# A change to a kernel

A Trainium2 kernel in raw Bass. Each change is traced through the code before it is run; then its result is given, and at the end why.

## The inputs

From the reference program:

~~~python
kernel_name = 'mk_macaron_d1_jaxref_r4_378d84'
~~~

The reference program's inputs, by name, type and shape:

~~~text
L0_attn_x: float32 [4, 1024, 256]
L0_attn_log_dt: float32 [256]
L0_attn_log_A_real: float32 [256, 32]
L0_attn_A_imag: float32 [256, 32]
L0_attn_C_real: float32 [256, 32]
L0_attn_C_imag: float32 [256, 32]
L0_attn_W: float32 [256, 256]
L0_attn_b: float32 [256]
L0_ffn_w1_w: float32 [1024, 256]
L0_ffn_w1_s: float32 [1024]
L0_ffn_w2_w: float32 [1024, 256]
L0_ffn_w2_s: float32 [1024]
L0_ffn_h1_w: float32 [1024, 1024]
L0_ffn_h1_s: float32 [1024]
L0_ffn_h2_w: float32 [1024, 1024]
L0_ffn_h2_s: float32 [1024]
L0_ffn_w3_w: float32 [256, 1024]
L0_ffn_w3_s: float32 [256]
~~~

## The kernel

This version passes the check below. Parts that the changes do not touch are left out, as marked.

~~~python
# ... lines 1 to 3 stand in the diff
from concourse import mybir
P = 128
D = 256
HID = 1024
KH = HID // P
B = 4
L = 1024
NB = L // P
NT = B * NB
CH = 512
TPC = CH // P
NC = B * L // CH
PASSES = 2 * NC
# ... lines 17 to 21 left out
F16 = mybir.dt.float16
# ... lines 23 to 26 left out
E0, E1, E2 = 10, 7, 8
EQ = 12
EX, ED, EI, EY, EG, EW = 10, 12, 18, 0, 6, 10
EP, EK, EC = 12, 9, 12
# ... lines 31 to 83 left out
    rows = np.arange(P)[:, None] < 64
# ... lines 85 to 89 left out
H1, H2, REST = 0, 8, 16
MIXED = [("u", 0), ("u", 1), ("u", 2), ("u", 3), ("d", 0), ("u", 4), ("u", 5), ("d", 1), ("u", 6), ("u", 7)]
UPS = [REST + n for n, (what, _) in enumerate(MIXED) if what == "u"]
DOWNS = [REST + n for n, (what, _) in enumerate(MIXED) if what == "d"]
MIXED_GATES = [sum(what == "u" for what, _ in MIXED[:n + 1]) - 1 for n in range(len(MIXED))]
USES = [(what, m, l) for what, m in MIXED for l in range(2 if what == "u" else 1)]
# ... lines 96 to 99 left out
POOL_CASTS = (1, 3, 5, 7, 9)
ACT_CASTS = (0, 2, 4, 6, 8, 10)
def T(i, s):
    return KH + SLOTS * i + s
# ... lines 104 to 109 left out
FIRST = 5
# ... lines 111 to 129 left out
ROUNDS = (range(0, 3), range(3, 4))
RC = 16
FACTORS_HIGH_AT, FACTORS_LOW_AT = T(1, 20), T(1, 23)
# ... lines 133 to 139 stand in the diff
        self.slot = slot
class Strand:
    def __init__(self, steps):
        self.steps, self.at, self.owed, self.over = steps, 0, 0.0, False
    def run(self, slot, time=None):
# ... lines 145 to 156 left out
    def wait_ge(self, sem, n):
        if n > self.seen.get(id(sem), 0):
            self.seen[id(sem)] = n
            self.e.wait_ge(sem, n)
class Chain:
    def __init__(self, e, w, sem):
        self.e, self.w, self.sem, self.n = e, w, sem, 0
# ... lines 164 to 167 left out
    def after(self, n=None):
# ... lines 169 to 178 left out
    def two(self, o, a, f, g, op0, op1):
        self.after()
        return self.done(self.e.tensor_scalar(o, a, f, g, op0, op1))
# ... lines 182 to 210 left out
def build_program(nc, x, w12, wh, w3, sc, s3, bias, wt, ks, cst, cst16, out):
    with ExitStack() as ctx:
        def sb(name, shape, dt=F32):
            return ctx.enter_context(nc.sbuf_tensor(name, shape, dt))
        def sem(name):
            return ctx.enter_context(nc.semaphore(name))
        wall = sb("wall", [P, 22528], F16)
        W12 = wall[:, 0:4096].rearrange("p (h l k n) -> p h l k n", h=2, l=2, k=2)
        WH = wall[:, 4096:20480].rearrange("p (l q k n) -> p l q k n", l=2, q=4, k=KH)
        W3 = wall[:, 20480:22528].rearrange("p (k n) -> p k n", k=KH)
        hab = sb("hab", [P, 2, KH, 2, CH], F16)
        h0 = sb("h0", [P, 2, 2, CH], F16)
        xr = sb("xr", [P, NT, D])
        xnp = sb("xnp", [P, TPC, D])
        sil = sb("sil", [P, 2, CH])
        ht = sb("ht", [P, 3, CH])
        g3 = sb("g3", [P, 3, NB, D])
        arena = sb("arena", [P, 10880])
# ... lines 229 to 234 left out
        scf = sb("scf", [P, 4, KH])
# ... lines 236 to 239 left out
        half = sb("half", [P, TPC])
        bad = sb("bad", [P, 12])
        los = sb("los", [P, N_SPLITS])
        one = sb("one", [P, 1])
        one2 = sb("one2", [P, 1])
# ... lines 245 to 250 stand in the diff
        dft16 = cs[:, C_DA:C_WC].bitcast(F16)
        inv16 = dft16[:, 6 * P:8 * P].rearrange("p (q h n) -> p q h n", q=2, h=2)
        win16 = cs[:, C_WC:C_END].bitcast(F16).rearrange("p (h n) -> p h n", h=2)
        w16 = wts[:, :, :].rearrange("p k n -> p (k n)").bitcast(F16).rearrange("p (h k n) -> p h k n", h=2, k=2)
# ... lines 255 to 269 left out
        s_ = [small[:, 448 + 64 * i:512 + 64 * i] for i in range(9)]
# ... lines 271 to 290 left out
        y16 = [pair16(arena[:, 6144 + 1024 * i:6144 + 1024 * (i + 1)]) for i in range(2)]
        yl_flat, yr_flat = arena[:, 4096:5120], arena[:, 5120:6144]
        yodd = arena[:, 5120:5632]
# ... lines 294 to 299 stand in the diff
        pieces += [(wh[:, 2048 * i:2048 * (i + 1)], wall[:, 4096 + 2048 * i:4096 + 2048 * (i + 1)]) for i in range(8)]
        pieces += [(w3, wall[:, 20480:22528])]
        def stage_of(i):
            k = i % STAGES
            return kt.rearrange("p j d -> p (j d)") if k == 3 else stage[:, 2048 * k:2048 * (k + 1)]
        s_x = [sem(f"s_x{i}") for i in range(NC)]
        s_x0a, s_cst, s_scl, s_ks, s_s3, s_bb, s_wt, s_dft = (sem(f"s_{n}") for n in (
            "x0a", "cst", "scl", "ks", "s3", "bb", "wt", "dft"))
        s_w0 = [sem(f"s_w0{i}") for i in range(2)]
        s_st = [sem(f"s_st{i}") for i in range(STAGES)]
        s_again = [sem(f"s_again{i}") for i in range(2)]
        s_out = [sem(f"s_out{i}") for i in range(NC)]
        s_cast, s_castp, s_cast2, s_same = sem("s_cast"), sem("s_castp"), sem("s_cast2"), sem("s_same")
        s_square, s_cube = sem("s_square"), sem("s_cube")
        s_up, s_hid, s_down = sem("s_up"), sem("s_hid"), sem("s_down")
        s_silu, s_gate, s_gelu, s_hi, s_lo = (sem(f"s_{n}") for n in ("silu", "gate", "gelu", "hi", "lo"))
        s_y, s_xup, s_sc, s_init = sem("s_y"), sem("s_xup"), sem("s_sc"), sem("s_init")
        s_ln, s_lnc, s_rs, s_rsc = sem("s_ln"), sem("s_lnc"), sem("s_rs"), sem("s_rsc")
        s_halved = sem("s_halved")
        s_nrm, s_phi, s_plo, s_t0 = sem("s_nrm"), sem("s_phi"), sem("s_plo"), sem("s_t0")
        s_tr = sem("s_tr")
        s_dve, s_pool = sem("s_dve"), sem("s_pool")
        s_ed, s_sin, s_half = sem("s_ed"), sem("s_sin"), sem("s_half")
        s_xn, s_xhi, s_yhi, s_ghi = sem("s_xn"), sem("s_xhi"), sem("s_yhi"), sem("s_ghi")
        s_pm, s_rnd, s_kt = ([sem(f"s_{n}{e}") for e in range(2)] for n in ("pm", "rnd", "kt"))
        s_spec, s_gd, s_xd, s_xf, s_inv, s_cg, s_proj = (sem(f"s_{n}") for n in (
# ... lines 326 to 331 stand in the diff
            return 3 * KH * i + KH * l + m
        def bank_use(i, what, n=0):
            if what == "up":
                return 34 * i - 2 + USES.index(("u", n // 2, n % 2)) if i else n
            if what == "hid":
                return 16 + 34 * i + n
            return 34 * i + 32 + (USES.index(("d", n, 0)) if i + 1 < PASSES else n)
        def bank_free(n):
            if n < 16:
                return (s_gate if n % 2 else s_silu), n // 2 + 1
            i, s = divmod(n - 16, 34)
            if s < 16:
                return s_lo, tile(i, 1, s) + 1
            what, m, l = USES[s - 16] if i + 1 < PASSES else ("d", s - 16, 0)
            if what == "u":
                return (s_gate if l else s_silu), KH * (i + 1) + m + 1
            return s_xup, 2 * i + m + 1
        def source(p):
            i, s = divmod(p, 3 * KH)
            return ht[:, (KH * i + s) % 3, :] if s < KH else psf[bank_use(i, "hid", s - KH) % MAIN][:, :]
# ... lines 352 to 357 stand in the diff
            return 16 * (i // STAGES + (i % STAGES > 0))
        def cast_of(p):
            return (s_castp, POOL_CASTS.index(p) + 1) if p in POOL_CASTS else (s_cast, ACT_CASTS.index(p) + 1)
        mark, pmark = {}, {}
# ... lines 362 to 477 left out
        def dve_program(e):
# ... lines 479 to 484 left out
            def split_low(p):
                l, m = p // KH % 3, p % KH
                w.wait_ge(s_hi, p + 1)
                e.scalar_tensor_tensor(
                    out=hab[:, buffer(p), m, 1, :], in0=source(p), scalar=2.0 ** E2 if l else 1.0,
                    in1=hab[:, buffer(p), m, 0, :], op0=ALU.mult, op1=ALU.subtract,
                    accum_out=los[:, p:p + 1]).then_inc(s_lo, 1)
            def gate(i, m):
                p = tile(i, 0, m)
# ... lines 494 to 509 stand in the diff
                w.wait_ge(s_y, at + 1)
                if i < NC:
                    w.wait_ge(s_x[i], 16)
                else:
                    w.wait_ge(s_dve, mark["x2", (i - NC) // 2][1])
                e.tensor_tensor(rows, rows, v, ALU.add).then_inc(s_xup, 1)
            def sums(i):
                c, rows = i % NC, rows_of(i)
                for t in range(TPC):
# ... lines 519 to 522 left out
                    else:
                        w.wait_ge(s_dve, mark["x2", c // 2][1])
# ... lines 525 to 701 left out
            def bias_rows(b):
                rows = xr[:, NB * b:NB * (b + 1), :]
# ... lines 704 to 722 left out
            def fixed(i, s):
                time, t = 0, now["slot"]
# ... lines 725 to 728 left out
                if t == KH - 1:
                    w.wait_ge(s_s3, 16)
                    e.tensor_scalar(s3b[:, :], s3b[:, :], 0.5 * 2.0 ** -E2, None, ALU.mult).then_inc(s_sc, 1)
                if t == PROJECTION_AT + 2:
# ... lines 733 to 735 left out
                    time += 700
                if t == TAPS_LOW_AT:
                    time += taps_low()
# ... lines 739 to 744 stand in the diff
                        time += conv_sums((u + 2) // 2, part)
                if 0 <= u + 1 < 2 * B:
                    if s == XFOLD_AT:
# ... lines 748 to 766 left out
                if 0 <= i < PASSES - 1:
                    at_sums, _, at_low = norm_slots(i)
# ... lines 769 to 774 left out
            def slot(i, s):
                now["slot"] = T(i, s)
                quota = (0 if s < 0 else TAPS_BESIDE[s] if i < FIRST - 1 else BESIDE[s]) - fixed(i, s)
                strand.run(now["slot"], quota)
            e.memset(one[:, :], 1.0).then_inc(s_init, 1)
            e.memset(hab[:, 1, 0, 0, :], 0.0).then_inc(s_init, 1)
# ... lines 781 to 783 left out
            for n, e2 in enumerate((-E0, E1 - E0, -E1, -E2)):
                e.tensor_scalar(scf[:, n, :], scr[:, n, :], 2.0 ** e2, None, ALU.mult).then_inc(s_sc, 1)
# ... lines 786 to 788 left out
            for m in range(KH):
                gate(0, m)
                if m:
                    split_low(tile(0, 0, m - 1))
                if m + 1 == KH:
# ... lines 794 to 803 stand in the diff
                            gate(i + 1, m)
                        last = tile(i + 1, 0, MIXED_GATES[n]) - (what == "u" and m + 1 < KH)
                        while behind <= last:
                            split_low(behind)
                            behind += 1
                        if what == "d":
                            down(i, m)
# ... lines 811 to 817 stand in the diff
                    e.tensor_scalar(los[:, :], los[:, :], 1e30, None, ALU.is_lt).then_inc(s_fl, 1)
                    w.wait_ge(s_fl, 2)
                    e.reduce_sum(tot[:, 0:1], los[:, :], AXX).then_inc(s_fl, 1)
                    e.reduce_sum(tot[:, 1:2], bad[:, 0:WEIGHT_PIECES], AXX).then_inc(s_fl, 1)
                    w.wait_ge(s_fl, 4)
                    e.tensor_tensor(tot[:, 0:1], tot[:, 0:1], tot[:, 1:2], ALU.subtract).then_inc(s_fl, 1)
                    for g in range(len(groups(i))):
# ... lines 825 to 831 stand in the diff
            ch = Chain(e, w, s_pool)
            now = {"slot": 0}
            def scales_of(i):
# ... lines 835 to 841 left out
                e.tensor_tensor(r, r, half[:, :], ALU.pow).then_inc(s_rs, 1)
# ... lines 843 to 875 left out
            def first_products(u):
# ... lines 877 to 879 left out
                w.wait_ge(s_dve, mark["xlo", u][1])
                if u:
                    w.wait_ge(s_dve, mark["y", u - 1][1])
                    w.wait_ge(s_inv, 2 * u)
                ch.done(e.tensor_tensor(xf[:, 0], xf[:, 1], xf[:, 2], ALU.add))
                yield 2600
                ch.after()
                total = ch.done(e.tensor_tensor(
# ... lines 888 to 895 stand in the diff
                        tv, xf[:, 0, 0:NB - j], g3[:, 0, j, ds].unsqueeze(1).to_broadcast([P, NB - j, P]), ALU.mult))
                    yield 300 + 2.3 * P * (NB - j)
                    ch.after(k)
                    add = e.tensor_tensor(acc[:, 0, j:NB], acc[:, 0, j:NB], tv, ALU.add)
                    if j + 1 == NB:
                        add.then_inc(s_c0, 1)
# ... lines 902 to 932 left out
            for i in range(PASSES):
                for s in range(SLOTS):
                    now["slot"] = T(i, s)
                    if 0 < i < PASSES - 1 and s == norm_slots(i)[0]:
                        scales_of(i + 1)
                    b = (i - FIRST + 1) // 2
# ... lines 939 to 944 stand in the diff
            def cast_first():
                w.wait_ge(s_w0[0], 16)
                e.activation(W12[:, 0, 0, :, 0:D], first_w[:, 0, :, 0:D], ACT.Copy).then_inc(s_cast, 1)
            def cast(p):
                w.wait_ge(s_st[p % STAGES], st_count(p))
                e.activation(pieces[p][1], stage_of(p), ACT.Copy).then_inc(s_cast, 1)
            def silu(i, m):
                n = KH * i + m
# ... lines 953 to 960 stand in the diff
                if l:
                    w.wait_ge(s_gelu, 2 * KH * i + s - KH + 1)
                else:
                    w.wait_ge(s_gate, KH * i + m + 1)
                e.activation(hab[:, buffer(p), m, 0, :], source(p), ACT.Copy,
                             scale=2.0 ** E2 if l else 1.0).then_inc(s_hi, 1)
            def gelu(i, s):
                l, m = divmod(s, KH)
                bank = source(tile(i, 1, s))
                w.wait_ge(s_hid, 2 * KH * i + s + 1)
                e.activation(bank, bank, ACT.Gelu, scale=scf[:, 2 + l, m:m + 1]).then_inc(s_gelu, 1)
            def high_first(k):
                w.wait_ge(s_t0, k + 1)
                e.activation(h0[:, k, 0, :], pss[k][:, :], ACT.Copy, scale=2.0 ** E0).then_inc(s_phi, 1)
            def norm(i, k):
# ... lines 976 to 978 left out
                rows = xr[:, TPC * (i % NC):TPC * (i % NC + 1), :]
# ... lines 980 to 985 left out
            def tables():
# ... lines 987 to 993 left out
                for q in range(2):
                    e.activation(pb[:, 2 * q, :], pj[q].rearrange("p d h j -> p (d h j)"), ACT.Copy,
                                 scale=2.0 ** EP).then_inc(s_half, 1)
# ... lines 997 to 1077 left out
            def slot(i, s):
                t = T(i, s)
                for p, at in CAST_AT.items():
                    if t == at:
                        cast(p)
                if t == PROJECTION_AT:
                    w.wait_ge(s_wt, 16)
                    e.activation(w16[:, 0].rearrange("p k n -> p (k n)"), wt_raw, ACT.Copy,
                                 scale=2.0 ** EW).then_inc(s_half, 1)
                if s >= 0 and i + 1 < PASSES:
                    for k in range(2):
                        if s == norm_slots(i)[1][k]:
                            norm(i + 1, k)
                for strand in strands:
                    strand.run(t)
                if t == TAPS_HIGH_AT:
                    taps_high()
                if t + 2 in SAME_AT[P_WH:P_W3]:
                    square(SAME_AT.index(t + 2))
                if t in SPECTRUM_COPY_AT:
                    spectrum(SPECTRUM_COPY_AT.index(t))
                u = i - FIRST
                if 0 <= u + 1 < 2 * B:
                    for part in range(2):
                        if s == XN_AT[part]:
                            x_normed(u + 1, part)
                    if s == XHIGH_AT:
                        x_high(u + 1)
                    for n in range(4):
                        if s == XOUT_AT[n]:
                            x_out(u + 1, n)
                if 0 <= u < 2 * B:
                    if s == YHIGH_AT:
                        y_high(u)
                    for half in range(2):
                        if s == YODD_AT[half]:
                            y_odd(u, half)
                        if s == GELU_AT[half]:
                            gelu_high(u, half)
# ... lines 1117 to 1122 left out
            for m in range(KH):
                silu(0, m)
                if m:
                    split_high(tile(0, 0, m - 1))
                if m + 1 == KH:
# ... lines 1128 to 1138 stand in the diff
                            silu(i + 1, m)
                        last = tile(i + 1, 0, MIXED_GATES[n]) - (what == "u" and m + 1 < KH)
                        while behind <= last:
                            split_high(behind)
# ... lines 1143 to 1145 left out
        def pe_program(e):
            w = Waits(e)
            side_free = [None] * 3
            def main(n):
                if n >= MAIN:
                    w.wait_ge(*bank_free(n - MAIN))
                return psf[n % MAIN]
            def side(k, sem, count):
                if side_free[k]:
                    w.wait_ge(*side_free[k])
                side_free[k] = sem, count
                return pss[k]
            def first_rows():
                w.wait_ge(s_cst, 16)
                banks = [side(k, s_plo, k + 1) for k in range(2)]
                for t in range(TPC):
                    w.wait_ge(s_nrm, t + 1)
                    for k in range(2):
# ... lines 1164 to 1174 stand in the diff
                        w.wait_ge(s_cast2, 1)
                    for k in range(2):
                        for part in range(2):
                            if i:
                                w.wait_ge(s_tr, 32 * i)
                            else:
                                w.wait_ge(s_plo if part else s_phi, k + 1)
# ... lines 1182 to 1184 left out
            def hidden(i, l, m, bank, ks):
                ms = slice(P * (m % 2), P * (m % 2 + 1))
                w.wait_ge(*cast_of(P_WH + 4 * l + m // 2))
                for k in ks:
                    p = tile(i, l, k)
                    w.wait_ge(s_lo, p + 1)
                    for part in range(2):
                        ins = e.matmul(bank[:, :], WH[:, l, m // 2, k, ms], hab[:, buffer(p), k, part, :],
# ... lines 1193 to 1198 stand in the diff
                    p = tile(i, 2, k)
                    w.wait_ge(s_lo, p + 1)
                    for part in range(2):
                        ins = e.matmul(bank[:, half:half + D], hab[:, buffer(p), k, part, P * t:P * (t + 1)],
                                       W3[:, k, :], start=(k == 0 and part == 0), stop=(k == KH - 1 and part == 1))
                    if k == KH - 1 and count:
                        ins.then_inc(s_down, 1)
            def rounds(r):
                marks, done = ((pmark, s_pool), (mark, s_dve))[r]
                for n in range(2 * len(ROUNDS[r])):
# ... lines 1209 to 1212 left out
                    bank = side(r, s_kt[r], 4 * (n + 1))
                    for d in range(0, 8, 2):
                        at = 8 * (n % 2) + d
# ... lines 1216 to 1220 left out
            def spectrum(q):
                w.wait_ge(s_dft, 16)
                w.wait_ge(s_dve, mark["k16"][1])
                bank = side(q % 2, s_gd, 2 * q + 1)
# ... lines 1225 to 1232 left out
                bank = side(2, s_gd, 2 * q + 2)
# ... lines 1234 to 1254 left out
            def projection(b, pair):
                w.wait_ge(s_dve, mark["w"][1])
                w.wait_ge(s_dve, mark["glo", 2 * b + 1, 1][1])
                bank = side(pair % 3, s_dve, mark["residual", b, pair][1])
# ... lines 1259 to 1264 left out
            def slot(i, s):
                for strand in strands:
                    strand.run(T(i, s))
                u = i - FIRST
                for n in range(4):
                    if T(i, s) == SPECTRUM_AT[n]:
                        spectrum(n)
                    if 0 <= u + 1 < 2 * B and s == XDFT_AT[n]:
                        x_transform(u + 1, n)
                    if u % 2 == 0 and 0 <= u // 2 - 1 < B and s == PROJECT_AT[n]:
                        projection(u // 2 - 1, n)
                for half in range(2):
                    if 0 <= u < 2 * B and s == INVERSE_AT[half]:
                        inverse(u, half)
            w.wait_ge(s_init, 2)
            for _ in range(WARM):
                e.matmul(psf[-1][:, :], hab[:, 1, 0, 0, 0:P], hab[:, 1, 0, 0, :], start=True, stop=True)
            first_rows()
            for m in range(KH):
# ... lines 1284 to 1290 stand in the diff
                        hidden(i, l, m, banks[m], range(KH - 2))
                    for m in range(EARLY):
                        hidden(i, l, m, banks[m], (KH - 2,))
# ... lines 1294 to 1299 left out
                if i + 1 < PASSES:
                    for n, (what, m) in enumerate(MIXED):
                        if what == "u":
# ... lines 1303 to 1322 stand in the diff
            w = Waits(e)
            def load_piece(p):
                if p >= STAGES:
# ... lines 1326 to 1329 left out
            def load_x(c):
                e.dma_start(xr[:, TPC * c:TPC * (c + 1), :], xv[:, TPC * c:TPC * (c + 1), :]).then_inc(s_x[c], 16)
# ... lines 1332 to 1677 left out
def kernel(**inputs):
# ... lines 1679 to 1702 left out
    args = [nc.dram_tensor(n, v.shape, F16 if v.dtype == np.float16 else F32, kind="ExternalInput").ap()
            for n, v in arrays.items()]
    args.append(nc.dram_tensor("out", (B, L, D), F32, kind="ExternalOutput").ap())
# ... lines 1706 to 1710 left out
~~~

## The check

Each version is built for the chip and then run in the instruction-level simulator with its race detector on. The run must end, and the outputs must be finite and agree with the reference within bounds. A version can fail by a data race, a semaphore race, a deadlock, NaN or inf, wrong values, a read of memory that it has not written, or a refusal by the build. The simulator fills memory that was never written with NaN and refuses most reads of bytes that still belong to an earlier tile. The race detector takes semaphore waits and drains, with what follows from them, as order. Queue order serves between TensorE's matmuls and transposes, except in the row-tile case below; on another engine it does not order a compute instruction's write after an earlier compute instruction's read, whatever the distance. It also counts as data races, when nothing orders them, two engines on one PSUM bank and 32-partition quadrant, reads included; two matmuls from different row tiles of one tiling mode into one bank and quadrant; and two Pool instructions in which different Q7 cores both read or both write the same 16 partitions, the cores being counted from each operand's start partition. A wait on an engine's compute instruction covers its earlier compute instructions. Most reads of SBUF or PSUM bytes last written under another tensor's name are refused, padding included.

## Change 1, to the kernel above

~~~diff
--- before.py
+++ after.py
@@ -1,3 +1,4 @@
+import itertools
 import math
 from contextlib import ExitStack
 import numpy as np
@@ -133,7 +134,56 @@
 SPREAD_AT = ((T(2, 2), T(2, 6), T(2, 11), T(2, 13), T(2, 20), T(2, 23)), (T(2, 8), T(2, 9)))
 HALF_AT = ((T(2, 4), T(2, 9), T(2, 14), T(2, 19), T(3, 4), T(3, 6)), (T(2, 11), T(2, 15)))
 MIX = ((0, 0), (0, 1), (1, 0))
-N_FFN_SPLITS = PASSES * 3 * KH
+FAST = 13
+QD, HF = KH // 2, CH // 2
+ROWS = [m + QD * r for m in range(QD) for r in range(2)]
+G12, G11, G22, G21, T1, T3, T2, T4 = range(8)
+U1, U3, U2 = T1, T3, T2
+WIDE = 7 * HF
+OPERAND = {1: G11, 2: G21, 3: G22, 4: T4, 5: T1, 6: T2, 7: T3}
+T_PARTS = ((G11, T1), (T1, T2), (T2, T4 + 1))
+PART_OF = {g: n for n, (lo, hi) in enumerate(T_PARTS) for g in range(lo, hi)}
+PSUM_TILES = {"keep": None, "first": (2, 6), "middle": (5, 7), "last": (3, 4)}
+def parts(l, q):
+    if l == 2:
+        return ((0, 2), (2, 4)) if q + 1 == QD else ((0, 4),)
+    return T_PARTS if q + 2 >= QD else ((G11, T4 + 1),)
+def splits_before(i, l, q, part):
+    n = 0
+    for at in itertools.product(range(FAST, PASSES), range(3), range(QD)):
+        if at == (i, l, q):
+            return n + part
+        n += len(parts(*at[1:]))
+    return n
+N_FAST_SPLITS = splits_before(PASSES, 0, 0, 0)
+POOL_TURNS = (17, 19, 22), (4, 5)
+SUMS_OF_WEIGHTS_AT = [T(12, s) for s in (9, 10, 11, 13, 14, 15, 16, 17)]
+def by_pool(l, q):
+    return q + 1 < QD if l == 0 else q + 2 < QD
+def turns_before(i, l, q, pool):
+    return sum(3 for at in itertools.product(range(FAST, PASSES), range(2), range(QD))
+               if at < (i, l, q) and by_pool(*at[1:]) == pool)
+def tiles_of(i, l):
+    return [t for q in (0, 2) for t in [("keep", i, l, q)] + [(kind, i, l, q + n) for n in range(2)
+                                                              for kind in ("first", "middle", "last")]]
+def fast_uses():
+    order, banks = [], []
+    for i in range(FAST, PASSES):
+        for l in (1, 2):
+            order += tiles_of(i, l)
+            if not banks:
+                banks = [n % 5 for n in range(len(order))]
+        if i + 1 < PASSES:
+            for what, m in MIXED:
+                order += [("u", i + 1, m, l) for l in range(2)] if what == "u" else [("d", i, m, 0)]
+        else:
+            order += [("d", i, g, 0) for g in range(3)] + [("flag", i, 0, 0)]
+    banks += [n % 8 for n in range(len(order) - len(banks))]
+    return order, banks
+FAST_USES, FAST_BANKS = fast_uses()
+BANK_OF = dict(zip(FAST_USES, FAST_BANKS))
+PLAIN_SPLITS = FAST * 3 * KH
+N_FFN_SPLITS = PLAIN_SPLITS + N_FAST_SPLITS
 N_SPLITS = N_FFN_SPLITS + 1 + 2 + 1 + 2 * B * 5
 class At:
     def __init__(self, slot):
@@ -245,6 +295,17 @@
         one3 = sb("one3", [P, 1])
         tot = sb("tot", [P, 2])
         flag = sb("flag", [1, 1], I32)
+        hab16 = hab[:, :, :, :, :].rearrange("p b k a n -> p (b k a n)")
+        hab32 = hab16.bitcast(F32)
+        stage_ = g3[:, :, :, :].rearrange("p c n d -> p (c n d)")
+        regions = [[a.bitcast(F16) for a in (arena[:, 0:WIDE], arena[:, WIDE:2 * WIDE], arena[:, 2 * WIDE:3 * WIDE],
+                                             stage_[:, 4096:4096 + WIDE])],
+                   [hab16[:, 2 * WIDE * q:2 * WIDE * (q + 1)] for q in range(QD)]]
+        tokens = [arena[:, 5376:7424], arena[:, 7424:9472]]
+        tokens_first = [hab32[:, 4096:6144], hab32[:, 6144:8192]]
+        kept = [ht[:, n, :] for n in range(2)]
+        sums16 = [[a[:, 1024 * n:1024 * (n + 1)].bitcast(F16).rearrange("p (q k n) -> p q k n", q=2, k=QD) for n in range(4)]
+                  for a in (xr[:, 0:16, :].rearrange("p t d -> p (t d)"), stage_)]
         def pair16(flat):
             return flat.bitcast(F16).rearrange("p (h n) -> p h n", h=2)
         ident = cs[:, C_ID:C_ID + P]
@@ -294,6 +355,7 @@
         MAIN, WARM = 5, 14
         psf = [ctx.enter_context(nc.psum_tensor(f"psf{i}", [P, CH], F32)) for i in range(MAIN)]
         pss = [ctx.enter_context(nc.psum_tensor(f"pss{i}", [P, CH], F32)) for i in range(8 - MAIN)]
+        fast_banks = psf + pss
         xv = x.rearrange("b (n p) d -> p (b n) d", p=P)
         ov = out.rearrange("b (n p) d -> p (b n) d", p=P)
         pieces = [(w12[:, 2048 * i:2048 * (i + 1)], wall[:, 2048 * i:2048 * (i + 1)]) for i in range(2)]
@@ -326,6 +388,10 @@
             "spec", "gd", "xd", "xf", "inv", "cg", "proj"))
         s_yodd = sem("s_yt")
         s_c0, s_xb = sem("s_c0"), sem("s_xb")
+        s_tile = {kind: sem(f"s_t{kind}") for kind in PSUM_TILES}
+        s_kept, s_gup, s_glow, s_hiq = (sem(f"s_{n}") for n in ("kept", "gup", "glow", "hiq"))
+        s_u1, s_u23, s_c22, s_c1221, s_loq = (sem(f"s_{n}") for n in ("u1", "u23", "c22", "c1221", "loq"))
+        s_turnp, s_turnd, s_wsum = sem("s_turnp"), sem("s_turnd"), sem("s_wsum")
         s_fl, s_flag = sem("s_fl"), sem("s_flag")
         s_turn, s_moved, s_chain = sem("s_turn"), sem("s_moved"), sem("s_chain")
         def tile(i, l, m):
@@ -352,6 +418,59 @@
         def buffer(p):
             i, s = divmod(p, 3 * KH)
             return (i + (s // KH == 1)) % 2
+        def row(i, m):
+            return ROWS[m] if i >= FAST else m
+        def quad(i, l, q):
+            return 2 * QD * (i - FAST) + QD * (l - 1) + q
+        def released(use):
+            kind, i, a, b = use
+            if kind == "u":
+                return (s_gate if b else s_silu), KH * i + a + 1
+            if kind == "d":
+                return s_xup, 2 * i + a + 1
+            n = quad(i, a, b) + 1
+            return {"keep": (s_kept, (n + 1) // 2), "first": (s_u1, n), "middle": (s_c22, n), "last": (s_c1221, n)}[kind]
+        def fast_tile(*use):
+            return fast_banks[BANK_OF[use]]
+        def up_bank(i, m, l):
+            return fast_tile("u", i, m, l) if i > FAST else psf[bank_use(i, "up", 2 * m + l) % MAIN]
+        def down_bank(i, g):
+            return fast_tile("d", i, g, 0) if i >= FAST else psf[bank_use(i, "down", g) % MAIN]
+        def region(i, l, q):
+            return regions[(i - FAST + (l == 1)) % 2][q]
+        def words(i, l, q):
+            return tokens_first[q % 2] if (i, l) == (FAST, 0) else tokens[q % 2]
+        def at(a, g, n=1):
+            return a[:, HF * g:HF * (g + n)]
+        def two(a, g, step):
+            return a[:, HF * g:].rearrange("p (c n) -> p c n", n=HF)[:, 0:step + 1:step, :]
+        def both(a):
+            return a.rearrange("p (c n) -> p c n", c=2)
+        def spread2(a):
+            return a.unsqueeze(1).to_broadcast([P, 2, HF])
+        def split_of(i, l, q, part=None):
+            return splits_before(i, l, q, len(parts(l, q)) if part is None else part + 1)
+        def words_free(i, l, q):
+            if q >= 2:
+                return s_loq, split_of(i, l, q - 2)
+            if (i, l) in ((FAST, 0), (FAST, 1)):
+                return None
+            return s_loq, (split_of(i, l - 1, q + 2) if l else split_of(i - 1, 2, q + 2))
+        def turned(i, l, q, n):
+            pool = by_pool(l, q)
+            return (s_turnp if pool else s_turnd), turns_before(i, l, q, pool) + n
+        def turn_tokens(e, w, i, l, q, sem):
+            g = words(i, l, q)
+            if l == 0:
+                w.wait_ge(s_gate, KH * i + 2 * q + 2)
+            else:
+                w.wait_ge(s_gup, quad(i, l, q) + 1)
+                w.wait_ge(s_glow, quad(i, l, q) + 1)
+            e.tensor_tensor(both(at(g, T1, 2)), both(at(g, G11, 2)), spread2(at(g, G12)), ALU.subtract).then_inc(sem, 1)
+            w.wait_ge(*turned(i, l, q, 1))
+            e.tensor_tensor(at(g, T2), at(g, T3), at(g, G11), ALU.add).then_inc(sem, 1)
+            w.wait_ge(*turned(i, l, q, 2))
+            e.tensor_tensor(at(g, T4), at(g, G21), at(g, T2), ALU.subtract).then_inc(sem, 1)
         def groups(i):
             return ((0, 2), (2, 1), (3, 1)) if i + 1 == PASSES else ((0, 2), (2, 2))
         def st_count(i):
@@ -494,16 +613,121 @@
                 w.wait_ge(s_up, 2 * (KH * i + m) + 2)
                 w.wait_ge(s_silu, KH * i + m + 1)
                 g = KH * i + m - 3
-                if g >= 0:
+                if i >= FAST:
+                    if free := words_free(i, 0, m // 2):
+                        w.wait_ge(*free)
+                elif g >= 0:
                     w.wait_ge(s_lo, tile(g // KH, 0, g % KH) + 1)
+                out = at(words(i, 0, m // 2), 2 * (m % 2), 2) if i >= FAST else source(p)
+                r = row(i, m)
                 e.scalar_tensor_tensor(
-                    out=source(p), in0=psf[bank_use(i, "up", 2 * m + 1) % MAIN][:, :], scalar=scf[:, 1, m:m + 1],
+                    out=out, in0=up_bank(i, m, 1)[:, :], scalar=scf[:, 1, r:r + 1],
                     in1=sil[:, m % 2, :], op0=ALU.mult, op1=ALU.mult).then_inc(s_gate, 1)
+            def low_quad(i, l, q):
+                g, r = words(i, l, q), region(i, l, q)
+                for n, (lo, hi) in enumerate(parts(l, q)):
+                    k = split_of(i, l, q, n)
+                    a, z = (HF * (lo - (l < 2)), HF * (hi - (l < 2)))
+                    w.wait_ge(s_hiq, k)
+                    c = PLAIN_SPLITS + k - 1
+                    e.scalar_tensor_tensor(
+                        out=r[:, WIDE + a:WIDE + z], in0=at(g, lo, hi - lo), scalar=2.0 ** E2 if l else 1.0,
+                        in1=r[:, a:z], op0=ALU.mult, op1=ALU.subtract, accum_out=los[:, c:c + 1]).then_inc(s_loq, 1)
+            def first_sums(i, l, q):
+                n, g = quad(i, l, q), words(i, l, q)
+                w.wait_ge(s_tile["first"], n + 1)
+                w.wait_ge(s_kept, n // 2 + 1)
+                if free := words_free(i, l, q):
+                    w.wait_ge(*free)
+                e.tensor_tensor(two(g, G11, U1 - G11), both(fast_tile("first", i, l, q)[:, :]),
+                                spread2(at(kept[n // 2 % 2], n % 2)), ALU.add).then_inc(s_u1, 1)
+            def middle_sums(i, l, q):
+                n, g = quad(i, l, q), words(i, l, q)
+                bank = fast_tile("middle", i, l, q)
+                w.wait_ge(s_tile["middle"], n + 1)
+                w.wait_ge(s_u1, n + 1)
+                e.tensor_tensor(both(at(g, U3, 2)), both(bank[:, :]), spread2(at(g, U1)), ALU.add).then_inc(s_u23, 1)
+                w.wait_ge(s_u23, n + 1)
+                e.tensor_tensor(at(g, G22), at(bank, 0), at(g, U2), ALU.add).then_inc(s_c22, 1)
+            def last_sums(i, l, q):
+                n, g = quad(i, l, q), words(i, l, q)
+                w.wait_ge(s_tile["last"], n + 1)
+                w.wait_ge(s_u23, n + 1)
+                e.tensor_tensor(two(g, G12, G21 - G12), both(fast_tile("last", i, l, q)[:, :]), both(at(g, U3, 2)),
+                                ALU.add).then_inc(s_c1221, 1)
+            def sum_weights(n):
+                l, which = divmod(n, 4)
+                a11, a12, a21, a22 = (WH[:, l, 2 * r:2 * r + 2, QD * c:QD * (c + 1), :] for r in range(2) for c in range(2))
+                s1, s2, s3, s4 = (t[:, :, :, :] for t in sums16[l])
+                w.wait_ge(s_castp, len(POOL_CASTS))
+                w.wait_ge(s_cast, len(ACT_CASTS))
+                if n == 0:
+                    for c in range(4):
+                        w.wait_ge(s_out[c], 16 * len(groups(NC + c)))
+                if n == 4:
+                    w.wait_ge(s_dve, mark["products", 2 * B - 1][1])
+                    w.wait_ge(s_c0, 2 * B)
+                if which in (1, 2):
+                    w.wait_ge(s_wsum, n)
+                if which == 0:
+                    e.tensor_tensor(s3, a11, a21, ALU.subtract).then_inc(s_wsum, 1)
+                elif which == 1:
+                    e.tensor_tensor(s2, a22, s3, ALU.subtract).then_inc(s_wsum, 1)
+                elif which == 2:
+                    e.tensor_tensor(s4, a12, s2, ALU.subtract).then_inc(s_wsum, 1)
+                else:
+                    e.scalar_tensor_tensor(out=s1, in0=a21, scalar=-1.0, in1=a22, op0=ALU.mult,
+                                           op1=ALU.subtract).then_inc(s_wsum, 1)
+                return 1300
+            def fast_layer(i, l):
+                s = KH * (l - 1)
+                slot(i, s)
+                slot(i, s + 1)
+                first_sums(i, l, 0)
+                middle_sums(i, l, 0)
+                slot(i, s + 2)
+                last_sums(i, l, 0)
+                slot(i, s + 3)
+                first_sums(i, l, 1)
+                middle_sums(i, l, 1)
+                last_sums(i, l, 1)
+                slot(i, s + 4)
+                first_sums(i, l, 2)
+                low_quad(i, l, 0)
+                middle_sums(i, l, 2)
+                slot(i, s + 5)
+                last_sums(i, l, 2)
+                slot(i, s + 6)
+                low_quad(i, l, 1)
+                first_sums(i, l, 3)
+                middle_sums(i, l, 3)
+                if l == 1:
+                    turn_tokens(e, w, i, l, 2, s_turnd)
+                slot(i, s + 7)
+                last_sums(i, l, 3)
+                low_quad(i, l, 2)
+                if l == 1:
+                    turn_tokens(e, w, i, l, 3, s_turnd)
+                    low_quad(i, l, 3)
+            def fast_mixed(i):
+                for n, (what, m) in enumerate(MIXED):
+                    if what == "u":
+                        gate(i + 1, m)
+                        if i >= FAST and m == 0:
+                            low_quad(i, 2, 3)
+                        if m in (3, 5):
+                            low_quad(i + 1, 0, (m - 3) // 2)
+                    else:
+                        down(i, m)
+                    slot(i, REST + n)
+                low_quad(i + 1, 0, 2)
+                turn_tokens(e, w, i + 1, 0, 3, s_turnd)
+                low_quad(i + 1, 0, 3)
             def down(i, g):
                 t0, n = groups(i)[g]
                 at = 2 * i + g
                 rows = rows_of(i)[:, t0:t0 + n, :]
-                v = psf[bank_use(i, "down", g) % MAIN][:, 0:D * n].rearrange("p (t d) -> p t d", t=n)
+                v = down_bank(i, g)[:, 0:D * n].rearrange("p (t d) -> p t d", t=n)
                 w.wait_ge(s_down, at + 1)
                 w.wait_ge(s_sc, 5)
                 e.tensor_tensor(v, v, s3b[:, :].unsqueeze(1).to_broadcast([P, n, D]), ALU.mult).then_inc(s_y, 1)
@@ -739,6 +963,8 @@
                 for q in range(4):
                     if t == SPECTRUM_OUT_AT[q]:
                         time += spectrum(q)
+                if t in SUMS_OF_WEIGHTS_AT:
+                    time += sum_weights(SUMS_OF_WEIGHTS_AT.index(t))
                 u = i - FIRST
                 for part in range(2):
                     if u >= -1 and (u + 2) // 2 < B and (u % 2 == part or u == -1) and s == SUMS_AT[u % 2][part]:
@@ -794,10 +1020,16 @@
                     split_low(tile(0, 0, m))
                 slot(0, m - KH)
             for i in range(PASSES):
-                for s in range(2 * KH):
-                    split_low(tile(i, 1, s))
-                    slot(i, s)
-                if i + 1 < PASSES:
+                if i >= FAST:
+                    for l in (1, 2):
+                        fast_layer(i, l)
+                else:
+                    for s in range(2 * KH):
+                        split_low(tile(i, 1, s))
+                        slot(i, s)
+                if FAST <= i + 1 < PASSES:
+                    fast_mixed(i)
+                elif i + 1 < PASSES:
                     behind = tile(i + 1, 0, 0)
                     for n, (what, m) in enumerate(MIXED):
                         if what == "u":
@@ -811,7 +1043,9 @@
                         slot(i, REST + n)
                 else:
                     assert strand.over
-                    w.wait_ge(s_lo, N_FFN_SPLITS)
+                    low_quad(i, 2, 3)
+                    w.wait_ge(s_lo, PLAIN_SPLITS)
+                    w.wait_ge(s_loq, N_FAST_SPLITS)
                     ch.after()
                     e.tensor_tensor(los[:, :], los[:, :], los[:, :], ALU.mult).then_inc(s_fl, 1)
                     w.wait_ge(s_fl, 1)
@@ -825,7 +1059,7 @@
                         down(i, g)
                         if g == 0:
                             w.wait_ge(s_fl, 6)
-                            e.tensor_scalar(flag[:, :], pss[0][0:1, 0:1], float(P * N_SPLITS), None,
+                            e.tensor_scalar(flag[:, :], fast_tile("flag", i, 0, 0)[0:1, 0:1], float(P * N_SPLITS), None,
                                             ALU.not_equal).then_inc(s_flag, 1)
         def pool_program(e):
             w = Waits(e)
@@ -888,8 +1122,6 @@
                     acc[:, 0], xf[:, 0], g3[:, 0, 0, ds].unsqueeze(1).to_broadcast([P, NB, P]), ALU.mult))
                 yield 2600
                 for j in range(1, NB):
-                    if j == 2:
-                        w.wait_ge(s_lo, tile(FIRST + u, 0, KH - 1) + 1)
                     tv = tmps[2][:, 0:(NB - j) * P].rearrange("p (n d) -> p n d", n=NB - j)
                     ch.after(total)
                     k = ch.done(e.tensor_tensor(
@@ -939,6 +1171,10 @@
                     if (i - FIRST) % 2 and s == SCALES_AT and 0 <= b < B:
                         conv_scales(b)
                     strand.run(now["slot"], 1700 if s in UPS else 3400)
+                    if i + 1 >= FAST and i + 1 < PASSES and s in POOL_TURNS[0]:
+                        turn_tokens(e, w, i + 1, 0, POOL_TURNS[0].index(s), s_turnp)
+                    if i >= FAST and s in POOL_TURNS[1]:
+                        turn_tokens(e, w, i, 1, POOL_TURNS[1].index(s), s_turnp)
             assert strand.over
         def act_program(e):
             w = Waits(e)
@@ -953,8 +1189,68 @@
                 w.wait_ge(s_sc, 4)
                 w.wait_ge(s_up, 2 * n + 1)
                 w.wait_ge(s_gate, n - 1)
-                e.activation(sil[:, m % 2, :], psf[bank_use(i, "up", 2 * m) % MAIN][:, :], ACT.Silu,
-                             scale=scf[:, 0, m:m + 1]).then_inc(s_silu, 1)
+                r = row(i, m)
+                e.activation(sil[:, m % 2, :], up_bank(i, m, 0)[:, :], ACT.Silu,
+                             scale=scf[:, 0, r:r + 1]).then_inc(s_silu, 1)
+            def keep(i, l, q):
+                n = quad(i, l, q) // 2
+                w.wait_ge(s_tile["keep"], n + 1)
+                if n > 1:
+                    w.wait_ge(s_u1, 2 * n - 2)
+                e.activation(kept[n % 2], fast_tile("keep", i, l, q)[:, :], ACT.Copy).then_inc(s_kept, 1)
+            def gelu_quad(i, l, q):
+                n, g = quad(i, l, q), words(i, l, q)
+                upper, lower = (scf[:, 1 + l, r:r + 1] for r in (q, q + QD))
+                w.wait_ge(s_u1, n + 1)
+                w.wait_ge(s_c1221, n + 1)
+                e.activation(at(g, G12, 2), at(g, G12, 2), ACT.Gelu, scale=upper).then_inc(s_gup, 1)
+                w.wait_ge(s_c22, n + 1)
+                e.activation(at(g, G22, 2), at(g, G22, 2), ACT.Gelu, scale=lower).then_inc(s_glow, 1)
+            def high_quad(i, l, q):
+                g, r = words(i, l, q), region(i, l, q)
+                for n, (lo, hi) in enumerate(parts(l, q)):
+                    a, z = (HF * (lo - (l < 2)), HF * (hi - (l < 2)))
+                    if l == 0:
+                        w.wait_ge(s_gate, KH * i + 2 * q + 2)
+                    else:
+                        w.wait_ge(s_gup, quad(i, l, q) + 1)
+                        w.wait_ge(s_glow, quad(i, l, q) + 1)
+                    if l < 2 and hi > T1:
+                        w.wait_ge(*turned(i, l, q, 1 if hi <= T2 else 3))
+                    e.activation(r[:, a:z], at(g, lo, hi - lo), ACT.Copy,
+                                 scale=2.0 ** E2 if l else 1.0).then_inc(s_hiq, 1)
+            def fast_layer(i, l):
+                s = KH * (l - 1)
+                slot(i, s)
+                slot(i, s + 1)
+                keep(i, l, 0)
+                slot(i, s + 2)
+                gelu_quad(i, l, 0)
+                slot(i, s + 3)
+                gelu_quad(i, l, 1)
+                slot(i, s + 4)
+                keep(i, l, 2)
+                high_quad(i, l, 0)
+                slot(i, s + 5)
+                high_quad(i, l, 1)
+                slot(i, s + 6)
+                gelu_quad(i, l, 2)
+                high_quad(i, l, 2)
+                slot(i, s + 7)
+                gelu_quad(i, l, 3)
+                if l == 1:
+                    high_quad(i, l, 3)
+            def fast_mixed(i):
+                for n, (what, m) in enumerate(MIXED):
+                    if what == "u":
+                        silu(i + 1, m)
+                        if i >= FAST and m == 0:
+                            high_quad(i, 2, 3)
+                        if m in (3, 5):
+                            high_quad(i + 1, 0, (m - 3) // 2)
+                    slot(i, REST + n)
+                high_quad(i + 1, 0, 2)
+                high_quad(i + 1, 0, 3)
             def split_high(p):
                 i, s = divmod(p, 3 * KH)
                 l, m = divmod(s, KH)
@@ -1128,11 +1424,19 @@
                     split_high(tile(0, 0, m))
                 slot(0, m - KH)
             for i in range(PASSES):
-                for s in range(2 * KH):
-                    gelu(i, s)
-                    split_high(tile(i, 1, s))
-                    slot(i, s)
-                if i + 1 < PASSES:
+                if i >= FAST:
+                    for l in (1, 2):
+                        fast_layer(i, l)
+                else:
+                    for s in range(2 * KH):
+                        gelu(i, s)
+                        split_high(tile(i, 1, s))
+                        slot(i, s)
+                if i + 1 == PASSES:
+                    high_quad(i, 2, 3)
+                elif i + 1 >= FAST:
+                    fast_mixed(i)
+                elif i + 1 < PASSES:
                     behind = tile(i + 1, 0, 0)
                     for n, (what, m) in enumerate(MIXED):
                         if what == "u":
@@ -1164,11 +1468,23 @@
                         ins = e.transpose(banks[k][:, P * t:P * (t + 1)], xnp[:, t, P * k:P * (k + 1)], ident)
                         if t + 1 == TPC:
                             ins.then_inc(s_t0, 1)
+            def fast_bank(*use):
+                n, bank = FAST_USES.index(use), BANK_OF[use]
+                behind = [m for m in range(n) if FAST_BANKS[m] == bank]
+                if behind:
+                    w.wait_ge(*released(FAST_USES[behind[-1]]))
+                elif bank < MAIN:
+                    end = bank_use(FAST, "hid")
+                    w.wait_ge(*bank_free(max(m for m in range(end - MAIN, end) if m % MAIN == bank)))
+                else:
+                    w.wait_ge(*side_free[bank - MAIN])
+                return fast_banks[bank]
             def up(i, m):
+                m, seq = row(i, m), m
                 ms = slice(P * (m % 4), P * (m % 4 + 1))
                 w.wait_ge(*cast_of(m // 4))
                 for l in range(2):
-                    bank = main(bank_use(i, "up", 2 * m + l))
+                    bank = fast_bank("u", i, seq, l) if i > FAST else main(bank_use(i, "up", 2 * seq + l))
                     if m > 1:
                         w.wait_ge(s_cast2, l + 2)
                     elif l:
@@ -1193,6 +1509,65 @@
                                        start=(k == 0 and part == 0), stop=(k == KH - 1 and part == 1))
                     if k == KH - 1:
                         ins.then_inc(s_hid, 1)
+            def product(i, l, q, p, out, ks):
+                g = OPERAND[p]
+                ms = slice(P * (q % 2), P * (q % 2 + 1))
+                if p in (3, 5, 6, 7):
+                    w.wait_ge(s_wsum, 4 * l)
+                for k in ks:
+                    w.wait_ge(s_loq, split_of(i, l - 1, k, PART_OF[g] if len(parts(l - 1, k)) == 3 else None))
+                    r = region(i, l - 1, k)
+                    if p in (1, 2, 4):
+                        stationary = WH[:, l - 1, q // 2 + 2 * (p == 4), k + QD * (p != 1), ms]
+                    else:
+                        stationary = sums16[l - 1][{5: 0, 6: 1, 7: 2, 3: 3}[p]][:, q // 2, k, ms]
+                    for part in range(2):
+                        a = WIDE * part + HF * (g - G11)
+                        ins = e.matmul(out, stationary, r[:, a:a + HF], start=(k == 0 and part == 0),
+                                       stop=(k + 1 == QD and part == 1))
+                return ins
+            def halves_of(kind, i, l, q):
+                return ((q, 1), (q + 1, 1)) if kind == "keep" else tuple((q, p) for p in PSUM_TILES[kind])
+            def left(use, bank, ks):
+                _, i, l, _ = use
+                q, p = halves_of(*use)[0]
+                product(i, l, q, p, at(bank, 0), ks)
+            def right(use, bank):
+                kind, i, l, _ = use
+                q, p = halves_of(*use)[1]
+                product(i, l, q, p, at(bank, 1), range(QD)).then_inc(s_tile[kind], 1)
+            def fast_layer(i, l):
+                tiles, s = tiles_of(i, l), KH * (l - 1)
+                early = tiles[:5 if (i, l) == (FAST, 1) else 7]
+                banks = []
+                for k in range(QD - 1):
+                    for n, use in enumerate(early):
+                        if not k:
+                            banks.append(fast_bank(*use))
+                        left(use, banks[n], (k,))
+                    slot(i, s + k)
+                for kinds in (("keep", "first", "last"), ("middle",)):
+                    for n, use in enumerate(early):
+                        if use[0] in kinds:
+                            left(use, banks[n], (QD - 1,))
+                for n, use in enumerate(tiles):
+                    if n >= len(early):
+                        banks.append(fast_bank(*use))
+                        left(use, banks[n], range(QD))
+                    right(use, banks[n])
+                    if n in (0, 5, 9, 11, 13):
+                        slot(i, s + 3 + (0, 5, 9, 11, 13).index(n))
+            def fast_down(i, t, bank, half, rows, count):
+                for m in rows:
+                    q, r = m % QD, m // QD
+                    w.wait_ge(s_loq, split_of(i, 2, q, r if q + 1 == QD else None))
+                    split = region(i, 2, q)
+                    for part in range(2):
+                        a = WIDE * part + CH * r + P * t
+                        ins = e.matmul(bank[:, half:half + D], split[:, a:a + P], W3[:, m, :],
+                                       start=(m == ROWS[0] and part == 0), stop=(m == ROWS[-1] and part == 1))
+                    if m == ROWS[-1] and count:
+                        ins.then_inc(s_down, 1)
             def down(i, t, bank, half, ks, count):
                 w.wait_ge(*cast_of(P_W3))
                 for k in ks:
@@ -1284,7 +1659,9 @@
                 up(0, m)
                 slot(0, m - KH)
             for i in range(PASSES):
-                for l in range(2):
+                for l in (1, 2) if i >= FAST else ():
+                    fast_layer(i, l)
+                for l in range(2) if i < FAST else ():
                     banks = []
                     for m in range(EARLY):
                         banks.append(main(bank_use(i, "hid", KH * l + m)))
@@ -1303,20 +1680,24 @@
                             up(i + 1, m)
                         else:
                             t0, count = groups(i)[m]
-                            bank = main(bank_use(i, "down", m))
+                            bank = fast_bank("d", i, m, 0) if i >= FAST else main(bank_use(i, "down", m))
                             for t in range(t0, t0 + count):
-                                down(i, t, bank, D * (t - t0), range(KH), t + 1 == t0 + count)
+                                if i >= FAST:
+                                    fast_down(i, t, bank, D * (t - t0), ROWS, t + 1 == t0 + count)
+                                else:
+                                    down(i, t, bank, D * (t - t0), range(KH), t + 1 == t0 + count)
                         slot(i, REST + n)
             i = PASSES - 1
-            banks = [main(bank_use(i, "down", g)) for g in range(len(groups(i)))]
-            for t in (0, 2):
-                down(i, t, banks[t // 2], 0, range(KH - 1), False)
+            banks = [fast_bank("d", i, g, 0) for g in range(len(groups(i)))]
+            for rows in (ROWS[:4], ROWS[4:6]):
+                for t in (0, 2, 3):
+                    fast_down(i, t, banks[max(t - 1, 0)], 0, rows, False)
             for g, (t0, n) in enumerate(groups(i)):
                 for t in range(t0, t0 + n):
-                    down(i, t, banks[g], D * (t - t0), (KH - 1,) if t % 2 == 0 else range(KH), t + 1 == t0 + n)
+                    fast_down(i, t, banks[g], D * (t - t0), ROWS if t == 1 else ROWS[6:], t + 1 == t0 + n)
                 if g == 0:
                     w.wait_ge(s_fl, 5)
-                    e.matmul(side(0, s_flag, 1)[0:1, 0:1], tot[:, 0:1], one[:, :], start=True,
+                    e.matmul(fast_bank("flag", i, 0, 0)[0:1, 0:1], tot[:, 0:1], one[:, :], start=True,
                              stop=True).then_inc(s_fl, 1)
             assert all(strand.over for strand in strands)
         def sp_program(e, flagged):
~~~

### Trace

1. The diff, hunk by hunk.
   - Imports and constants: `itertools`, `FAST = 13`, the block indices `G12..T4`, `parts`, `splits_before`, the turn lists, and the bank plan `FAST_USES`/`FAST_BANKS`. `N_FFN_SPLITS` becomes `PLAIN_SPLITS + N_FAST_SPLITS`.
   - Buffers: aliases `regions` (arena, g3, hab), `tokens` (arena 5376:9472), `tokens_first` (hab32 4096:8192), `kept` (ht 0 and 1), `sums16` (xr rows 0:16 and g3). No new large tensor.
   - `fast_banks = psf + pss`, plus new semaphores `s_tile`, `s_kept`, `s_u1`, `s_u23`, `s_c22`, `s_c1221`, `s_gup`, `s_glow`, `s_hiq`, `s_loq`, `s_turnp`, `s_turnd`, `s_wsum`.
   - Helpers: `words_free`, `released`, `turn_tokens`, `split_of`.
   - Vector: new `gate` output, `low_quad`, the three sums, `sum_weights`, `fast_layer`, `fast_mixed`, a new end of program.
   - Pool: one `s_lo` wait removed, turns added. Scalar: `keep`, `gelu_quad`, `high_quad`. TensorE: `fast_bank`, `product`, `fast_layer`, `fast_down`.

2. Is the seven-product algebra right? `turn_tokens` gives T1 = G11-G12, T3 = G22-G12, T2 = T3+G11, T4 = G21-T2. `sum_weights` gives s3 = a11-a21, s2 = a22-s3, s4 = a12-s2, s1 = -a21-a22.
   - First: C11 = P2+P1 and U1 = P6+P1. Middle: U3 = P5+U1, U2 = P7+U1, C22 = P5+U2. Last: C12 = P3+U3, C21 = P4+U2.
   - This is the Winograd form with consistent signs. `two(g, G12, 3)` picks blocks 0 and 3, which are G12 and G21.

3. Do row and token orders agree? `ROWS` = 0,4,1,5,2,6,3,7. Gate m = 0 writes blocks 0,1 (row 0) and m = 1 writes blocks 2,3 (row 4). Tokens 0:256 are column "2" in both. `fast_down` reads `CH * r + P * t`, the same layout. Consistent.

4. Do the counts of splits fit `los`? Per fast pass, l = 0 has 1+1+3+3 = 8, l = 1 has 8, l = 2 has 1+1+1+2 = 5, so 21. Three passes give 63. `c = PLAIN_SPLITS + k - 1` runs 312 to 374, all within `N_FFN_SPLITS` = 375.

5. Extents. A region is 2*WIDE = 3584 halves. Four in hab end at 14336 of 16384; three in arena end at float 5376, where `tokens` begins; the fourth ends at 5888 of 6144 in g3. A words buffer is 8*256 = 2048 floats. Nothing overruns.

6. Is PSUM accumulation in a shared bank sound? `right` opens a group with start in the other half of the same bank, and by the Trainium skill's page on PSUM that clears the bits of the whole bank. Every `left` has done its last k before `right(use, banks[n])`, so the cleared bits belong to a finished sum.

7. Vector `fast_mixed(12)`, the first trip. Do the words come free in time? For (13,0), q = 0,1: `words_free` returns None. Gate m = 4 (q = 2) waits for `split_of(13, 0, 0)` = 1; `low_quad(i + 1, 0, 0)` is issued at m = 3, earlier. Gate m = 6 waits for 2, issued at m = 5. Then `low_quad(13,0,2)` and `(13,0,3)` bring `s_loq` to 1+1+3+3 = 8. Nothing stands in its own way here.

8. TensorE at (13, 1): early tiles are keep0, first0, middle0, last0, first1 in banks 0 to 4. Each `product` waits for `s_loq` 8 at most, reached, and products 3, 5, 6 and 7 also for `s_wsum` 4, which Vector's `sum_weights` raises in pass 12. Rights follow, so the `keep` and `first` tiles for q = 0 complete. Tile 5 (middle1, bank 0) needs `s_kept` 1, from Scalar's `keep(i, l, 0)` at slot 1. Tiles 6 to 8 need q = 0's sums. These are free of any cycle.

9. Vector `fast_layer(13, 1)`, run by hand. `first_sums(13,1,0)`: `words_free` tests `(i, l) in ((FAST, 0), (FAST, 1))` and returns None. The middle and last sums of q = 0 follow, then q = 1 likewise. So far no `s_loq` wait and no `s_loq` increment; the value stays 8. Next come these lines:
   `slot(i, s + 4)`, `first_sums(i, l, 2)`, `low_quad(i, l, 0)`.

10. What does `first_sums(13, 1, 2)` wait for? It runs `if free := words_free(i, l, q): w.wait_ge(*free)`. With q = 2 the first branch is taken: `return s_loq, split_of(i, l, q - 2)`, which is `split_of(13, 1, 0)`. `len(parts(1, 0))` is 1, since q+2 = 2 is below QD = 4, so the value is `splits_before(13, 1, 0, 1)` = 8 + 1 = 9. `Waits.wait_ge` emits it because 9 was not seen before. Needed: `s_loq` >= 9.

11. Who makes the ninth increment? Only `low_quad` carries `.then_inc(s_loq, 1)`, always on Vector. The ninth is `low_quad(13, 1, 0)`, on the line after `first_sums(i, l, 2)`. Could another path issue it sooner? The low_quad calls in the diff are those of `fast_layer`, `fast_mixed` and the last pass; the omitted lines are unchanged and cannot name the new function. `turn_tokens` on Pool increments only `s_turnp`. The Vector queue is strict FIFO by the Trainium skill's page on PSUM, so a wait at its head blocks the instruction behind it. Vector waits for itself.

12. Is the pattern different for q = 3, to test the reading? There `low_quad(i, l, 1)` stands before `first_sums(i, l, 3)`, as the wait for `split_of(i, l, 1)` requires. Only q = 2 is reversed. The wait itself is real: `tokens[q % 2]` is shared by q = 0 and q = 2, and q = 0's G11 has still to be read by `low_quad`.

13. Remaining places, briefly. `sum_weights(0)` at T(12, 9) waits for `s_out` of chunks 0 to 3 at 32 each, written in passes 8 to 11; that closes the reuse of xr. `sum_weights(4)` waits for the products and for `s_c0` = 16 before g3 is overwritten. The removed Pool wait on `s_lo` may have guarded `tmps[2]` or only paced; its definition is left out. `tokens` over arena against `projection(3, n)` in pass 13 rests on unprinted slots too. Neither is settled by the printed lines.

14. Weighing. The arithmetic, counts and bank plan hold. The self-wait in `fast_layer(13, 1)` is certain on every schedule: `s_loq` stays at 8 against 9 on the engine that alone can raise it. Scalar's later work, TensorE and the outputs then starve. A race over arena or from the removed wait is only possible. The forecast is a hang in pass 13.

Verdict before the run: it deadlocks (chance of passing: 4 in 100).

### Result

The version deadlocked.

~~~text
DeadlockException: Deadlock detected!
simulate(): machine quiescent with 44 timeline(s) still parked — deadlock:
  core 0 I-16244: parked on SemWait { wait: SyncWait { sync_type: semaphore, id: 193, ant_name: Some("s_u1"), wait_mode: sem_ge_imm, wait_value: Some(3), wait_reg: None }, receive_overhead_ns: 29 }
  core 0 I-21999: pa
~~~

## Trying a fix

Steps 10 and 11 found this fault. The printed wait, `s_u1` for 3, is for the increment of `first_sums(13, 1, 2)`, which Vector never reaches past `s_loq` 9; the message is cut before Vector's own line. The repair must issue `low_quad(i, l, 0)` first.

~~~diff
--- before.py
+++ after.py
@@ -693,6 +693,6 @@
                 last_sums(i, l, 1)
                 slot(i, s + 4)
+                low_quad(i, l, 0)
                 first_sums(i, l, 2)
-                low_quad(i, l, 0)
                 middle_sums(i, l, 2)
                 slot(i, s + 5)
~~~

The ninth `s_loq` increment now precedes its wait, in both layers of every fast pass. `low_quad(i, l, 0)` needs Scalar's `keep(i, l, 2)` and Pool's turn; the keep tile asks only for `s_c22` of the first group, so no new cycle appears. No count or space changes. The hang may have hidden a race in the reused arena, through `projection` in pass 13 or the dropped Pool wait, which keeps the odds moderate. Chance of passing: 66 in 100.

The patched version passed the check.

The run confirms the reorder: each `s_loq` wait of `first_sums(i, l, 2)` now follows its increment. It cures the fault and keeps the whole change; the patched version was not run on a chip. The forecast's "asks only for `s_c22` of the first group" is false: `product` also waits for `s_loq`, and in pass 13, layer 2, that tile takes bank 7. Pool's turn is needed in layer 1 only, since `high_quad` waits for `turned` only where `l < 2`. Its arena and Pool doubts were guesses at left-out lines.

## Why change 1 failed

The deciding rule is in-order issue, from the Trainium skill's page on PSUM: the VectorE queue is strict FIFO, so a wait cannot be met by an instruction behind it on the same engine. Before the change, `gate` waited for the `s_lo` of the split three rows back, which `split_low` had already issued. The `s_loq` wait stays and guards the shared words buffer. A chip would hang as well (not run).

The trace in hindsight. The forecast was right; steps 10 and 11 decided it. Recounted: the splits per fast pass are 8 + 8 + 5 = 21, 63 over three passes, and columns 312 to 374 lie below 375. One number in step 13 is false: `sum_weights(4)` waits for `s_c0` at `2 * B`, which is 8 with B = 4, not 16. The forecast does not rest on it. Step 13 rested on left-out lines for the removed `s_lo` wait and for arena against the last projection. The patched version keeps both unchanged, so the check reports no fault there. Step 11 also leaned on the omitted lines being unchanged, which is sound because `low_quad` is a new name.

To carry over. When a change reuses a buffer for a later item under a semaphore wait, check that the call which makes the awaited increment stands earlier in the same engine's program if that engine is its only producer.
